# Rescheduling the second batch's shared-expert units in the layer 0 phase of a fused two-layer attention and MoE kernel

A Trainium2 kernel in Tile, reviewed for correctness before it was run.

## The reference

~~~python
import numpy as np
import jax
import jax.numpy as jnp
def _softmax(x, axis=-1):
    return jax.nn.softmax(x, axis=axis)
def _gelu(x):
    return jax.nn.gelu(x, approximate=True)
def _silu(x):
    return jax.nn.silu(x)
def _sigmoid(x):
    return jax.nn.sigmoid(x)
def _layernorm(x, axis=-1, eps=1e-05):
    m = jnp.mean(x, axis=axis, keepdims=True)
    v = jnp.var(x, axis=axis, keepdims=True)
    return (x - m) / jnp.sqrt(v + eps)
def _scatter_add(tgt, idx, src, axis=0):
    return tgt.at[idx].add(src)
def _segment_sum(src, seg, n):
    return jax.ops.segment_sum(src, seg, n)
kernel_name = 'mk_prb_d2_jaxref_r8_89f004'
def setup_inputs(seed: int=0):
    np.random.seed(seed)
    _w = jnp.asarray
    def _L0_attn_setup():
        import jax, jax.numpy as jnp
        import numpy as np
        DIM = 128
        N_HEADS = 16
        HEAD_DIM = DIM // N_HEADS
        SCALE = HEAD_DIM ** (-0.5)
        key = jax.random.key(seed)
        kx, kq, kk, kv = jax.random.split(key, 4)
        x = jax.random.normal(kx, (2, 256, DIM), dtype=jnp.float32)
        bv_q = jax.random.normal(kq, (N_HEADS, HEAD_DIM), dtype=jnp.float32) * 0.02
        bv_k = jax.random.normal(kk, (N_HEADS, HEAD_DIM), dtype=jnp.float32) * 0.02
        bv_v = jax.random.normal(kv, (N_HEADS, HEAD_DIM), dtype=jnp.float32) * 0.02
        return {'x': x, 'bv_q': bv_q, 'bv_k': bv_k, 'bv_v': bv_v}
    _L0_attn_in = _L0_attn_setup()
    def _L0_ffn_setup():
        import jax, jax.numpy as jnp
        import numpy as np
        DIM = 128
        INTER = 64
        E = 32
        TOPK = 4
        GROUPS = 8
        TOPK_GROUPS = 4
        SHARED_INTER = 2 * INTER
        ROUTE_SCALE = 1.0
        B, S = (8, 512)
        def _gate(xf, gw, gb):
            T = xf.shape[0]
            scores = jax.nn.softmax((xf @ gw + gb).astype(jnp.float32), axis=-1)
            original_scores = scores
            scores_g = scores.reshape(T, GROUPS, E // GROUPS)
            group_scores = jnp.sum(jax.lax.top_k(scores_g, 2)[0], axis=-1)
            gidx = jax.lax.top_k(group_scores, TOPK_GROUPS)[1]
            keep = jnp.zeros((T, GROUPS), bool).at[jnp.arange(T)[:, None], gidx].set(True)
            masked = jnp.where(keep[:, :, None], scores_g, -jnp.inf).reshape(T, E)
            indices = jax.lax.top_k(masked, TOPK)[1]
            weights = jnp.take_along_axis(original_scores, indices, axis=1) * ROUTE_SCALE
            return (weights.astype(xf.dtype), indices)
        key = jax.random.key(seed)
        ks = jax.random.split(key, 16)
        def xav(k, shape):
            fan_in, fan_out = (shape[-2], shape[-1])
            lim = np.sqrt(6.0 / (fan_in + fan_out))
            return jax.random.uniform(k, shape, jnp.float32, -lim, lim)
        return {'x': jax.random.normal(ks[0], (B, S, DIM), jnp.float32), 'gw': xav(ks[1], (DIM, E)), 'gb': jnp.zeros((E,), jnp.float32), 'w1': xav(ks[2], (E, DIM, INTER)), 'b1': jnp.zeros((E, INTER), jnp.float32), 'w3': xav(ks[3], (E, DIM, INTER)), 'b3': jnp.zeros((E, INTER), jnp.float32), 'w2': xav(ks[4], (E, INTER, DIM)), 'b2': jnp.zeros((E, DIM), jnp.float32), 'sw1': xav(ks[5], (DIM, SHARED_INTER)), 'sb1': jnp.zeros((SHARED_INTER,), jnp.float32), 'sw3': xav(ks[6], (DIM, SHARED_INTER)), 'sb3': jnp.zeros((SHARED_INTER,), jnp.float32), 'sw2': xav(ks[7], (SHARED_INTER, DIM)), 'sb2': jnp.zeros((DIM,), jnp.float32)}
    _L0_ffn_in = _L0_ffn_setup()
    def _L1_attn_setup():
        import jax, jax.numpy as jnp
        import numpy as np
        N_HEAD = 16
        POS_EMB_RADIUS = 128
        EMB = 128
        key = jax.random.key(seed)
        ks = jax.random.split(key, 6)
        B, S, E = (2, 256, EMB)
        hd = E // N_HEAD
        x = jax.random.normal(ks[0], (B, S, E), dtype=jnp.float32)
        pos_emb_k = jax.random.normal(ks[1], (2 * POS_EMB_RADIUS, hd), dtype=jnp.float32) * 0.02
        scale = 1.0 / np.sqrt(E)
        Wq = jax.random.normal(ks[2], (E, E), dtype=jnp.float32) * scale
        Wk = jax.random.normal(ks[3], (E, E), dtype=jnp.float32) * scale
        Wv = jax.random.normal(ks[4], (E, E), dtype=jnp.float32) * scale
        Wproj = jax.random.normal(ks[5], (E, E), dtype=jnp.float32) * scale
        return {'x': x, 'pos_emb_k': pos_emb_k, 'Wq': Wq, 'Wk': Wk, 'Wv': Wv, 'Wproj': Wproj}
    _L1_attn_in = _L1_attn_setup()
    def _L1_ffn_setup():
        import jax, jax.numpy as jnp
        import numpy as np
        E = 16
        K = 4
        G = 4
        TG = 2
        NS = 2
        H = 128
        I = 176
        SCALE = 1.0
        def _gate(x2d, gate_w, gate_bias):
            T = x2d.shape[0]
            logits = x2d.astype(jnp.float32) @ gate_w.astype(jnp.float32).T
            scores = jax.nn.sigmoid(logits)
            sfc = scores + gate_bias[None, :]
            grp = sfc.reshape(T, G, E // G)
            top2, _ = jax.lax.top_k(grp, 2)
            group_scores = top2.sum(-1)
            _, gidx = jax.lax.top_k(group_scores, TG)
            gmask = jnp.zeros((T, G), sfc.dtype).at[jnp.arange(T)[:, None], gidx].set(1.0)
            smask = jnp.repeat(gmask, E // G, axis=1) > 0
            tmp = jnp.where(smask, sfc, 0.0)
            _, topk_idx = jax.lax.top_k(tmp, K)
            topk_w = jnp.take_along_axis(scores, topk_idx, axis=1)
            topk_w = topk_w / (topk_w.sum(-1, keepdims=True) + 1e-20)
            return (topk_idx, topk_w * SCALE)
        key = jax.random.key(seed)
        ks = jax.random.split(key, 8)
        bound = 1.0 / np.sqrt(H)
        return {'hidden_states': jax.random.normal(ks[0], (1, 128, H), jnp.float32), 'gate_w': jax.random.uniform(ks[1], (E, H), jnp.float32, -bound, bound), 'gate_bias': jnp.zeros((E,), jnp.float32), 'gate_proj': jax.random.normal(ks[2], (E, I, H), jnp.float32) * 0.02, 'up_proj': jax.random.normal(ks[3], (E, I, H), jnp.float32) * 0.02, 'down_proj': jax.random.normal(ks[4], (E, H, I), jnp.float32) * 0.02, 'shared_gate_w': jax.random.normal(ks[5], (I * NS, H), jnp.float32) * 0.02, 'shared_up_w': jax.random.normal(ks[6], (I * NS, H), jnp.float32) * 0.02, 'shared_down_w': jax.random.normal(ks[7], (H, I * NS), jnp.float32) * 0.02}
    _L1_ffn_in = _L1_ffn_setup()
    _d = {'L0_attn_x': _L0_attn_in['x'], 'L0_attn_bv_q': _L0_attn_in['bv_q'], 'L0_attn_bv_k': _L0_attn_in['bv_k'], 'L0_attn_bv_v': _L0_attn_in['bv_v'], 'L0_ffn_gw': _L0_ffn_in['gw'], 'L0_ffn_gb': _L0_ffn_in['gb'], 'L0_ffn_w1': _L0_ffn_in['w1'], 'L0_ffn_b1': _L0_ffn_in['b1'], 'L0_ffn_w3': _L0_ffn_in['w3'], 'L0_ffn_b3': _L0_ffn_in['b3'], 'L0_ffn_w2': _L0_ffn_in['w2'], 'L0_ffn_b2': _L0_ffn_in['b2'], 'L0_ffn_sw1': _L0_ffn_in['sw1'], 'L0_ffn_sb1': _L0_ffn_in['sb1'], 'L0_ffn_sw3': _L0_ffn_in['sw3'], 'L0_ffn_sb3': _L0_ffn_in['sb3'], 'L0_ffn_sw2': _L0_ffn_in['sw2'], 'L0_ffn_sb2': _L0_ffn_in['sb2'], 'L1_attn_pos_emb_k': _L1_attn_in['pos_emb_k'], 'L1_attn_Wq': _L1_attn_in['Wq'], 'L1_attn_Wk': _L1_attn_in['Wk'], 'L1_attn_Wv': _L1_attn_in['Wv'], 'L1_attn_Wproj': _L1_attn_in['Wproj'], 'L1_ffn_gate_w': _L1_ffn_in['gate_w'], 'L1_ffn_gate_bias': _L1_ffn_in['gate_bias'], 'L1_ffn_gate_proj': _L1_ffn_in['gate_proj'], 'L1_ffn_up_proj': _L1_ffn_in['up_proj'], 'L1_ffn_down_proj': _L1_ffn_in['down_proj'], 'L1_ffn_shared_gate_w': _L1_ffn_in['shared_gate_w'], 'L1_ffn_shared_up_w': _L1_ffn_in['shared_up_w'], 'L1_ffn_shared_down_w': _L1_ffn_in['shared_down_w']}
    _x0 = _d['L0_attn_x']
    _d['L0_attn_x'] = jax.random.normal(jax.random.fold_in(jax.random.key(seed), 1), (2, 1024, 128), dtype=_x0.dtype)
    del _x0
    return _d
def reference(L0_attn_x, L0_attn_bv_q, L0_attn_bv_k, L0_attn_bv_v, L0_ffn_gw, L0_ffn_gb, L0_ffn_w1, L0_ffn_b1, L0_ffn_w3, L0_ffn_b3, L0_ffn_w2, L0_ffn_b2, L0_ffn_sw1, L0_ffn_sb1, L0_ffn_sw3, L0_ffn_sb3, L0_ffn_sw2, L0_ffn_sb2, L1_attn_pos_emb_k, L1_attn_Wq, L1_attn_Wk, L1_attn_Wv, L1_attn_Wproj, L1_ffn_gate_w, L1_ffn_gate_bias, L1_ffn_gate_proj, L1_ffn_up_proj, L1_ffn_down_proj, L1_ffn_shared_gate_w, L1_ffn_shared_up_w, L1_ffn_shared_down_w):
    def _L0_attn_ref(x, bv_q, bv_k, bv_v):
        import jax, jax.numpy as jnp
        import numpy as np
        DIM = 128
        N_HEADS = 16
        HEAD_DIM = DIM // N_HEADS
        SCALE = HEAD_DIM ** (-0.5)
        B, T, D = x.shape
        H, HD = (N_HEADS, HEAD_DIM)
        x_h = x.reshape(B, T, H, HD)
        Q = x_h * jnp.sign(bv_q)
        K = x_h * jnp.sign(bv_k)
        V = x_h * jnp.sign(bv_v)
        scores = jnp.einsum('bqhd,bkhd->bhqk', Q, K) * SCALE
        causal = jnp.tril(jnp.ones((T, T), dtype=bool))
        attn = jnp.where(causal, jax.nn.sigmoid(scores * 4.0), 0.0)
        out = jnp.einsum('bhqk,bkhd->bqhd', attn, V)
        return out.reshape(B, T, D)
    def _L0_ffn_ref(x, gw, gb, w1, b1, w3, b3, w2, b2, sw1, sb1, sw3, sb3, sw2, sb2):
        import jax, jax.numpy as jnp
        import numpy as np
        DIM = 128
        INTER = 64
        E = 32
        TOPK = 4
        GROUPS = 8
        TOPK_GROUPS = 4
        SHARED_INTER = 2 * INTER
        ROUTE_SCALE = 1.0
        B, S = (8, 512)
        def _gate(xf, gw, gb):
            T = xf.shape[0]
            scores = jax.nn.softmax((xf @ gw + gb).astype(jnp.float32), axis=-1)
            original_scores = scores
            scores_g = scores.reshape(T, GROUPS, E // GROUPS)
            group_scores = jnp.sum(jax.lax.top_k(scores_g, 2)[0], axis=-1)
            gidx = jax.lax.top_k(group_scores, TOPK_GROUPS)[1]
            keep = jnp.zeros((T, GROUPS), bool).at[jnp.arange(T)[:, None], gidx].set(True)
            masked = jnp.where(keep[:, :, None], scores_g, -jnp.inf).reshape(T, E)
            indices = jax.lax.top_k(masked, TOPK)[1]
            weights = jnp.take_along_axis(original_scores, indices, axis=1) * ROUTE_SCALE
            return (weights.astype(xf.dtype), indices)
        shape = x.shape
        xf = x.reshape(-1, DIM)
        T = xf.shape[0]
        weights, indices = _gate(xf, gw, gb)
        cw = jnp.zeros((T, E), xf.dtype).at[jnp.arange(T)[:, None], indices].add(weights)
        def body(y, p):
            w1e, b1e, w3e, b3e, w2e, b2e, we = p
            h = jax.nn.silu(xf @ w1e + b1e) * (xf @ w3e + b3e)
            return (y + we[:, None] * (h @ w2e + b2e), None)
        y0 = jnp.zeros_like(xf)
        y, _ = jax.lax.scan(body, y0, (w1, b1, w3, b3, w2, b2, cw.T))
        z = jax.nn.silu(xf @ sw1 + sb1) * (xf @ sw3 + sb3) @ sw2 + sb2
        return (y + z).reshape(shape)
    def _L1_attn_ref(x, pos_emb_k, Wq, Wk, Wv, Wproj):
        import jax, jax.numpy as jnp
        import numpy as np
        N_HEAD = 16
        POS_EMB_RADIUS = 128
        EMB = 128
        B, S, E = x.shape
        H = N_HEAD
        hd = E // H
        r = POS_EMB_RADIUS
        P = 2 * r
        q = (x @ Wq.T).reshape(B, S, H, hd).transpose(0, 2, 1, 3)
        k = (x @ Wk.T).reshape(B, S, H, hd).transpose(0, 2, 1, 3)
        v = (x @ Wv.T).reshape(B, S, H, hd).transpose(0, 2, 1, 3)
        att_rel_pos = jnp.einsum('bhsd,pd->bhsp', q, pos_emb_k)
        ar = jnp.arange(S)
        att_idxs = jnp.clip(ar[None, :] - ar[:, None], -r, r - 1) % P
        att_pos = att_rel_pos[:, :, ar[:, None], att_idxs]
        attn_val = jnp.einsum('bhqd,bhkd->bhqk', q, k)
        attn_scale = 1.0 / jnp.sqrt(jnp.asarray(hd, x.dtype))
        att = jax.nn.softmax((attn_val + att_pos) * attn_scale, axis=-1)
        y = jnp.einsum('bhqk,bhkd->bhqd', att, v)
        y = y.transpose(0, 2, 1, 3).reshape(B, S, E)
        return y @ Wproj.T
    def _L1_ffn_ref(hidden_states, gate_w, gate_bias, gate_proj, up_proj, down_proj, shared_gate_w, shared_up_w, shared_down_w):
        import jax, jax.numpy as jnp
        import numpy as np
        E = 16
        K = 4
        G = 4
        TG = 2
        NS = 2
        H = 128
        I = 176
        SCALE = 1.0
        def _gate(x2d, gate_w, gate_bias):
            T = x2d.shape[0]
            logits = x2d.astype(jnp.float32) @ gate_w.astype(jnp.float32).T
            scores = jax.nn.sigmoid(logits)
            sfc = scores + gate_bias[None, :]
            grp = sfc.reshape(T, G, E // G)
            top2, _ = jax.lax.top_k(grp, 2)
            group_scores = top2.sum(-1)
            _, gidx = jax.lax.top_k(group_scores, TG)
            gmask = jnp.zeros((T, G), sfc.dtype).at[jnp.arange(T)[:, None], gidx].set(1.0)
            smask = jnp.repeat(gmask, E // G, axis=1) > 0
            tmp = jnp.where(smask, sfc, 0.0)
            _, topk_idx = jax.lax.top_k(tmp, K)
            topk_w = jnp.take_along_axis(scores, topk_idx, axis=1)
            topk_w = topk_w / (topk_w.sum(-1, keepdims=True) + 1e-20)
            return (topk_idx, topk_w * SCALE)
        orig_shape = hidden_states.shape
        x = hidden_states.reshape(-1, H)
        topk_idx, topk_w = _gate(x, gate_w, gate_bias)
        combine_w = (jax.nn.one_hot(topk_idx, E, dtype=x.dtype) * topk_w[..., None]).sum(1)
        g = jnp.einsum('th,eih->tei', x, gate_proj)
        u = jnp.einsum('th,eih->tei', x, up_proj)
        act = jax.nn.silu(g) * u
        y = jnp.einsum('tei,ehi,te->th', act, down_proj, combine_w)
        sg = x @ shared_gate_w.T
        su = x @ shared_up_w.T
        y = y + jax.nn.silu(sg) * su @ shared_down_w.T
        return y.reshape(orig_shape)
    x = L0_attn_x
    xn = _layernorm(x, axis=-1)
    x = x + _L0_attn_ref(xn, L0_attn_bv_q, L0_attn_bv_k, L0_attn_bv_v) + _L0_ffn_ref(xn, L0_ffn_gw, L0_ffn_gb, L0_ffn_w1, L0_ffn_b1, L0_ffn_w3, L0_ffn_b3, L0_ffn_w2, L0_ffn_b2, L0_ffn_sw1, L0_ffn_sb1, L0_ffn_sw3, L0_ffn_sb3, L0_ffn_sw2, L0_ffn_sb2)
    xn = _layernorm(x, axis=-1)
    x = x + _L1_attn_ref(xn, L1_attn_pos_emb_k, L1_attn_Wq, L1_attn_Wk, L1_attn_Wv, L1_attn_Wproj) + _L1_ffn_ref(xn, L1_ffn_gate_w, L1_ffn_gate_bias, L1_ffn_gate_proj, L1_ffn_up_proj, L1_ffn_down_proj, L1_ffn_shared_gate_w, L1_ffn_shared_up_w, L1_ffn_shared_down_w)
    return x
_drawn_inputs = setup_inputs
def setup_inputs(seed=0):
    import zlib
    import numpy as np
    out = dict(_drawn_inputs(seed))
    spreads = {'L0_ffn_gb': (0.0, 0.8),
     'L0_ffn_b1': (0.0, 0.8),
     'L0_ffn_b3': (0.0, 0.8),
     'L0_ffn_b2': (0.0, 2.0),
     'L0_ffn_sb1': (0.0, 0.8),
     'L0_ffn_sb3': (0.0, 0.8),
     'L0_ffn_sb2': (0.0, 2.0),
     'L1_ffn_gate_bias': (0.0, 2.0)}
    factors = {'L0_ffn_gw': 8.0,
     'L0_ffn_w1': 8.0,
     'L0_ffn_w3': 8.0,
     'L0_ffn_w2': 8.0,
     'L0_ffn_sw1': 7.694,
     'L0_ffn_sw3': 7.25,
     'L0_ffn_sw2': 7.191,
     'L1_attn_pos_emb_k': 166.699,
     'L1_attn_Wq': 8.0,
     'L1_attn_Wk': 8.0,
     'L1_attn_Wv': 8.0,
     'L1_attn_Wproj': 8.0,
     'L1_ffn_gate_w': 64.0,
     'L1_ffn_gate_proj': 64.0,
     'L1_ffn_up_proj': 64.0,
     'L1_ffn_down_proj': 64.0,
     'L1_ffn_shared_gate_w': 36.647,
     'L1_ffn_shared_up_w': 32.846,
     'L1_ffn_shared_down_w': 32.949}
    for name, (base, spread) in spreads.items():
        noise = np.random.default_rng([zlib.crc32(name.encode()), seed]).standard_normal(out[name].shape)
        drawn = base * np.exp(spread * noise) if base else spread * noise
        out[name] = jnp.asarray(drawn.astype(out[name].dtype))
    for name, factor in factors.items():
        out[name] = (out[name] * factor).astype(out[name].dtype)
    return out
~~~

## The kernel before

This version deadlocked:

~~~text
DeadlockException: Deadlock detected!
Tile bx0_1887 (needed by I-1888, InstDMACopy from kernel.py::462) is waiting for a slot of tag 'bx0' (without tag= or offset=, a tile's tag is its name) of pool 'l0' (bufs=2); all of that tag's slots are held by bx0_1698, bx0_1798.
Tile qm_2768 (needed by I-2769, InstTensorScalarPtr from kernel.py::533) is waiting for a slot of tag 'qm' (without tag= or offset=, a tile's tag is its name) of pool 'l0' (bufs=2); all of that tag's slots are held by qm_1704, qm_2241.
Tile yT_1753 (needed by I-1755, InstTensorScalarPtr from kernel.py::292) is waiting for a slot of tag 'yT' (without tag= or offset=, a tile's tag is its name) of pool 'moe' (bufs=2); all of that tag's slots are held by yT_773, yT_820.
Tile turn_1772 (needed by I-1773, InstMatmult from kernel.py::473) is waiting for a slot of tag 'ffn' of pool 'ps_ffn0' (bufs=1); all of that tag's slots are held by ffn_1751.
Tile bw0_1877 (needed by I-1889, InstDMACopy from kernel.py::467) is waiting for a slot of tag 'bw0' (without tag= or offset=, a tile's tag is its name) of pool 'l0' (bufs=3); all of that tag's slots are held by bw0_1588, bw0_1688, bw0_1788.
If the tiles on a line above must be live at the same time, raise bufs= for their tag or give some of them another tag.
  line 1259, in kernel: with tile.TileContext(nc) as tc:
~~~

Parts that the change does not touch are left out, as marked.

~~~python
import math
from contextlib import ExitStack
from functools import partial
import concourse.bass as bass
import concourse.tile as tile
from concourse import mybir
from concourse.masks import make_identity
from concourse._compat import with_exitstack
F32 = mybir.dt.float32
AF = mybir.ActivationFunctionType
ALU = mybir.AluOpType
AX = mybir.AxisListType
PSUM = bass.MemoryType.PSUM
DRAM = bass.MemoryType.DRAM
P = 128
D = 128
B = 2
T = 1024
NT = T // P
TB = 512
NB = T // TB
H = 16
HD = D // H
NS = 4
NG = 4
EPS = 1e-5
BIG = 3.0e38
# ... lines 28 to 32 left out
WX = 4 * I1H + 2 * D
NBLK = (B * T * K1 + E1 * (P - 1)) // P
NTT = B * NT
NBLK0 = -(-((T * K0 + E0 * (P - 1)) // P) // 4) * 4
NQ0 = NBLK0 // 4
W = 512
NEAR = 3 * P
RAD = 128
@with_exitstack
def fused_layers_kernel(ctx: ExitStack, tc: tile.TileContext, a: dict, out: bass.AP):
    nc = tc.nc
    const = ctx.enter_context(tc.tile_pool(name="const", bufs=1))
    l1w = ctx.enter_context(tc.tile_pool(name="w1pool", bufs=1, side="right"))
    moe_pool = tc.tile_pool(name="moe", bufs=2, side="right")
    moe = moe_pool.__enter__()
    dram = ctx.enter_context(tc.tile_pool(name="dram", bufs=1, space=DRAM))
    psum = {}
    def psum_pools(n_big, n_acc, n_ffn, n_sm):
        held = ExitStack()
        for name, n in (("big", n_big), ("acc", n_acc), ("ffn", n_ffn), ("sm", n_sm)):
            if n:
                psum[name] = held.enter_context(tc.tile_pool(name=f"ps_{name}{n_sm}", bufs=n, space=PSUM))
        return held
    def big():
        return psum["big"].tile([P, 2, TB], F32, tag="big", name="big")
    def acc():
        return psum["acc"].tile([P, TB], F32, tag="acc", name="acc")
    def small():
        if "sm" not in psum:
            return big()[:, 0, :]
        return psum["sm"].tile([P, TB], F32, tag="sm", name="sm")
# ... lines 64 to 66 left out
    early = ctx.enter_context(tc.tile_pool(name="early", bufs=1))
    l0_pool = tc.tile_pool(name="l0", bufs=1)
    l0 = l0_pool.__enter__()
    def load(pool, name, shape, src=None):
        t = pool.tile(shape, F32, tag=name, name=name, bufs=1)
# ... lines 72 to 75 left out
    xs = [l0.tile([P, NT, D], F32, tag=f"x{b}", name=f"x{b}") for b in range(B)]
# ... lines 77 to 96 left out
    sdw = moe.tile([P, 3, D], F32, tag="sdw", name="sdw", bufs=1)
# ... lines 98 to 103 left out
    pos = const.tile([P, 2 * RAD], F32, tag="pos", name="pos")
    for m in range(H):
        nc.sync.dma_start(pos[m * HD:(m + 1) * HD, :], a["posT"])
    ident = const.tile([P, P], F32, tag="ident", name="ident")
    make_identity(nc, ident)
    mask = const.tile([P, NS], F32, tag="mask", name="mask")
# ... lines 110 to 112 left out
    def sign(src, name):
        pos_ = const.tile([P, 1], F32, tag=name + "p", name=name + "p")
        neg_ = const.tile([P, 1], F32, tag=name + "n", name=name + "n")
        sg = const.tile([P, 1], F32, tag=name + "s", name=name + "s")
# ... lines 117 to 121 left out
    sqk = const.tile([P, 1], F32, tag="sqk", name="sqk")
    nc.vector.tensor_mul(sqk, sq, sk)
    mqk = const.tile([P, NS], F32, tag="mqk", name="mqk")
    nc.vector.tensor_scalar(mqk, mask, sqk, None, ALU.mult)
    msv = const.tile([P, NS], F32, tag="msv", name="msv")
    nc.vector.tensor_scalar(msv, mask, sv, None, ALU.mult)
    posd = const.tile([P, 2 * RAD], F32, tag="posd", name="posd")
# ... lines 129 to 132 left out
    is_aux = const.tile([P, NS], F32, tag="is_aux", name="is_aux")
    not_aux = const.tile([P, NS], F32, tag="not_aux", name="not_aux")
    pick = const.tile([P, D], F32, tag="pick", name="pick")
# ... lines 136 to 143 left out
    k_add = const.tile([P, 2, NS], F32, tag="k_add", name="k_add")
    for i, col in enumerate((lo_col, hi_col)):
        nc.vector.tensor_scalar(k_add[:, i, :], not_aux, col, None, ALU.mult)
        nc.vector.tensor_add(k_add[:, i, :], k_add[:, i, :], is_aux)
    rev = const.tile([P, E0], F32, tag="rev", name="rev")
    nc.gpsimd.iota(rev, [[-1, E0]], base=E0, channel_multiplier=0,
                   allow_small_or_imprecise_dtypes=True)
    ahead = l1w.tile([P, P], F32, tag="ahead", name="ahead")
    ones = l1w.tile([P, P], F32, tag="ones", name="ones")
# ... lines 153 to 155 left out
    lower = l1w.tile([P, E1, E1], F32, tag="lower", name="lower")
# ... lines 157 to 159 left out
    filled = l1w.tile([P, NTT], F32, tag="filled", name="filled")
    nc.gpsimd.iota(filled, [[P, NTT]], base=0, channel_multiplier=0, allow_small_or_imprecise_dtypes=True)
    block_no = l1w.tile([P, NBLK], F32, tag="block_no", name="block_no")
    nc.gpsimd.iota(block_no, [[1, NBLK]], base=0, channel_multiplier=0, allow_small_or_imprecise_dtypes=True)
    zeros = const.tile([P, D], F32, tag="zeros", name="zeros")
    nc.gpsimd.memset(zeros, 0.0)
    twice = l0.tile([M0, 2], F32, tag="twice", name="twice")
    nc.gpsimd.iota(twice, [[1, 2]], base=0, channel_multiplier=2, allow_small_or_imprecise_dtypes=True)
    def layernorm(x, xn, pool):
        st = pool.tile([P, NT, 6], F32, tag="ln_st", name="ln_st")
        mv = pool.tile([P, NT, 2], F32, tag="ln_mv", name="ln_mv")
# ... lines 171 to 173 left out
        var = pool.tile([P, NT], F32, tag="ln_var", name="ln_var")
        root = pool.tile([P, NT], F32, tag="ln_root", name="ln_root")
        t = pool.tile([P, NT], F32, tag="ln_t", name="ln_t")
        rstd = pool.tile([P, NT], F32, tag="ln_rstd", name="ln_rstd")
# ... lines 178 to 202 left out
    def top_k(work, n_rows, n, k, pool, tag, each=None):
        picked = None if each else pool.tile([P, n_rows, n], F32, tag=tag + "p", name=tag + "p")
        best = pool.tile([P, n_rows], F32, tag=tag + "b", name=tag + "b")
        eq = pool.tile([P, n_rows, n], F32, tag=tag + "e", name=tag + "e")
        order = rev[:, E0 - n:E0].unsqueeze(1).to_broadcast([P, n_rows, n])
        for j in range(k):
# ... lines 209 to 218 left out
            else:
                one = pool.tile([P, n_rows, n], F32, tag=tag + "o", name=tag + "o")
# ... lines 221 to 226 left out
    def top_groups(sc, n, g, k, pool, tag):
        v = sc.rearrange("p t (g m) -> p (t g) m", g=g)
        names = ["hi", "lo", "hj", "lj"]
        t = {m: pool.tile([P, NT * g], F32, tag=tag + m, name=tag + m) for m in names}
# ... lines 231 to 239 left out
        gs = pool.tile([P, NT, g], F32, tag=tag + "gs", name=tag + "gs")
# ... lines 241 to 254 left out
    def ffn_block(parts, xT, yT, bias_mm, out_bias):
        held = {}
        for i, part in enumerate(parts):
            units.append((part, xT, held, i == 0, i == len(parts) - 1, yT, bias_mm, out_bias))
    def open_unit():
# ... lines 260 to 263 left out
        sg = moe.tile([P, TB], F32, tag="sg", name="sg")
        t = moe.tile([P, TB], F32, tag="t", name="t")
        h = moe.tile([P, TB], F32, tag="h", name="h", bufs=3)
# ... lines 267 to 277 left out
    def close_unit():
# ... lines 279 to 282 left out
        if first:
            held["y"] = psum["ffn"].tile([P, TB], F32, tag="ffn", name="ffn")
# ... lines 285 to 294 left out
    slots_x = dram.tile([NBLK * P, D], F32, tag="slots_x", name="slots_x")
    wx = dram.tile([E1 * P, WX], F32, tag="wx", name="wx")
    slots_y = dram.tile([NBLK * P, D], F32, tag="slots_y", name="slots_y")
    wx0 = dram.tile([E0 * P, 3 * P], F32, tag="wx0", name="wx0")
    slots0_x = [dram.tile([NBLK0 * P, D], F32, tag=f"slots0_x{b}", name=f"slots0_x{b}") for b in range(B)]
    slots0_y = [dram.tile([NBLK0 * P, D], F32, tag=f"slots0_y{b}", name=f"slots0_y{b}") for b in range(B)]
# ... lines 301 to 315 left out
    def paced(d):
        tc.add_manual_dep(d.ins, last_exp["name"], mybir.DependencyInfo(
            mybir.DependencyClass.Sync, mybir.DependencyReason.SCHED_ONLY), reason="pace")
    def normed0(b):
        xn0[b] = l0.tile([P, T], F32, tag=f"xn{b}", name=f"xn{b}")
        layernorm(xs[b], xn0[b], l0)
    def turned0(b):
        xT0[b] = l0.tile([P, T], F32, tag=f"xT{b}", name=f"xT{b}")
        transpose_tokens(xn0[b], xT0[b])
    cw_of = {}
    def gate0(b):
        ps = gate_logits(xT0[b], gw, E0)
        sc = l0.tile([P, NT, E0], F32, tag="sc", name="sc")
        red = l0.tile([P, NT], F32, tag="red", name="red")
        work = cw_of[b] = l0.tile([P, NT, E0], F32, tag="work", name="work")
# ... lines 331 to 336 left out
        nc.vector.tensor_tensor(sc, sc, spread(red, E0), ALU.mult)
        keep = yield from top_groups(sc, E0, G0, KG0, l0, "g0")
        drop = l0.tile([P, NT, G0], F32, tag="drop", name="drop")
        nc.vector.tensor_scalar(drop, keep, -1.0, BIG, ALU.add, ALU.mult)
# ... lines 341 to 356 left out
    chosen0 = [l0.tile([P, NT, E0], F32, tag=f"chosen0{j}", name=f"chosen0{j}") for j in range(K0)]
    some0 = l0.tile([P, NT, E0], F32, tag="some0", name="some0")
    share0 = [moe.tile([P, NT, K0], F32, tag=f"share0{b}", name=f"share0{b}", bufs=1) for b in range(B)]
    slot0 = [moe.tile([P, NT, K0], U32, tag=f"slot0{b}", name=f"slot0{b}", bufs=1) for b in range(B)]
    row0 = [l0.tile([1, NBLK0], U32, tag=f"row0{b}", name=f"row0{b}") for b in range(B)]
    bias0 = [l0.tile([P, 2, NBLK0 // 2], F32, tag=f"bias0{b}", name=f"bias0{b}") for b in range(B)]
    def turned_biases():
        t = l0.tile([M0, 2, P], F32, tag="b13", name="b13")
        ps = quads(small())
        for i, bias in enumerate((b1, b3)):
            nc.tensor.transpose(ps[0:M0, i, :], bias, ident)
        nc.vector.tensor_copy(t, ps[0:M0, 0:2, :])
        return t
    counted, hot = {}, {}
    def counted0(b):
        cwT0[b] = l0.tile([E0, T], F32, tag="cwT", name="cwT")
# ... lines 373 to 378 left out
        some = some0.rearrange("p t e -> p (t e)")
        for i, m in enumerate((ahead, ones)):
            nc.tensor.matmul(ps[:, i * NT * E0:(i + 1) * NT * E0], m, some, start=True, stop=True)
        counted[b] = l0.tile([P, 2, NT, E0], F32, tag="counted", name="counted")
        nc.vector.tensor_copy(counted[b].rearrange("p i t e -> p (i t e)"), ps)
    def sort0(b):
        yield
        rank, in_tile = (counted[b][:, i] for i in range(2))
        at = l0.tile([P, NT, E0], F32, tag="at0", name="at0")
        count = [l0.tile([P, E0], F32, tag=f"count{i}", name=f"count{i}") for i in range(4)]
# ... lines 389 to 412 left out
        slot = l0.tile([P, NT, K0], F32, tag="slot0f", name="slot0f")
# ... lines 414 to 418 left out
        row = l0.tile([P, NBLK0], F32, tag="row0f", name="row0f")
# ... lines 420 to 428 left out
        hot[b] = l0.tile([M0, 2, NBLK0], F32, tag="hot", name="hot")
# ... lines 430 to 453 left out
    def fetch0(g):
        b, i = divmod(g, NQ0)
        w = l0.tile([P, 4, 2 * P], F32, tag="bw0", name="bw0", bufs=3)
# ... lines 457 to 460 left out
        x = l0.tile([P, 4, P], F32, tag="bx0", name="bx0", bufs=2)
        d = nc.sync.dma_start(x, slots0_x[b][4 * i * P:4 * (i + 1) * P, :].rearrange("(i p) d -> p i d", p=P))
        for name in scatters0[b]:
            tc.add_manual_dep(d.ins, name, mybir.DependencyInfo(
                mybir.DependencyClass.Sync, mybir.DependencyReason.DATA), reason="any slot")
        for k, row in enumerate(rows):
            nc.sync.dma_start(w[:, k, :], wx0[bass.ds(row, P), k % 2 * P:(k % 2 + 2) * P])
        quad_w[g], quad_x[g] = w, x
    def turn0(g):
        ps = quads(psum["ffn"].tile([P, TB], F32, tag="ffn", name="turn"))
# ... lines 471 to 473 left out
        quad_xT[g] = l0.tile([P, 4, P], F32, tag="bxT0", name="bxT0")
        nc.vector.tensor_copy(quad_xT[g], ps)
    def hidden0(g):
        b, i0 = divmod(g, NQ0)
        ps = psum["ffn"].tile([P, TB], F32, tag="ffn", name="hidden").rearrange("p (m j c) -> p m j c", m=2, j=2)
# ... lines 479 to 485 left out
        sg = l0.tile([P, 2, P], F32, tag="bsg0", name="bsg0")
        quad_h[g] = l0.tile([P, 2, P], F32, tag="bh0", name="bh0", bufs=2)
# ... lines 488 to 493 left out
    def outputs0(g):
# ... lines 495 to 501 left out
        y = l0.tile([P, 4, P], F32, tag="by0", name="by0", bufs=2)
# ... lines 503 to 505 left out
    def gather0(b, i):
        t, j = i // K0, i % K0
        y = moe.tile([P, D], F32, tag="got0", name="got0", bufs=6)
# ... lines 509 to 517 left out
    def blocks0(b):
        parts = [(P, sw1, sw3, sw2, sb1, sb3)]
        def output(q):
            yT0[b, q] = moe.tile([P, TB], F32, tag="yT", name="yT")
# ... lines 522 to 528 left out
    def scores0(i):
        b, s, q, kt = steps0[i]
        if kt == q == 0:
            masked[b, s] = l0.tile([P, T], F32, tag="qm", name="qm", bufs=2)
            nc.vector.tensor_scalar(masked[b, s], xT0[b], mqk[:, s:s + 1], None, ALU.mult)
            if s == 0:
                attn0[b] = l0.tile([P, T], F32, tag="attn", name="attn", bufs=2)
# ... lines 536 to 543 left out
        at = l0.tile([P, NG, TB], F32, tag="at", name="at", bufs=2)
        for j, sc in enumerate(halves):
            e = nc.scalar.activation(
                at[:, 2 * j:2 * j + 2, off:TB], sc[:, :, off:TB], AF.Sigmoid, scale=4.0 / math.sqrt(HD)
# ... lines 548 to 573 left out
    def merged0(b):
        x2s[b] = const.tile([P, NT, D], F32, tag=f"x2{b}", name=f"x2{b}")
# ... lines 576 to 580 left out
    def normed1(b):
        xn1[b] = const.tile([P, T], F32, tag=f"xn1{b}", name="xn1")
        layernorm(x2s[b], xn1[b], moe)
    def turned1(b):
        xT1[b] = const.tile([P, T], F32, tag=f"xT1{b}", name=f"xT1{b}")
        transpose_tokens(xn1[b], xT1[b])
    chosen = [l1w.tile([P, NTT, E1], F32, tag=f"chosen{j}", name=f"chosen{j}") for j in range(K1)]
    share = l1w.tile([P, NTT, K1], F32, tag="share", name="share")
    def gate1(b):
        ps = gate_logits(xT1[b], gate_w, E1)
        sc = l1w.tile([P, NT, E1], F32, tag="sc", name="sc1")
        sf = l1w.tile([P, NT, E1], F32, tag="sf", name="sf1")
        red = l1w.tile([P, NT], F32, tag="red", name="red1")
# ... lines 594 to 610 left out
    slot_of = l1w.tile([P, NTT, K1], U32, tag="slot_of", name="slot_of")
    weight_row = l1w.tile([1, NBLK], U32, tag="weight_row", name="weight_row")
    def sort1():
        wide = [P, NTT, E1]
        some = l1w.tile(wide, F32, tag="some", name="some")
        at = l1w.tile(wide, F32, tag="at", name="at1")
        count = l1w.tile([P, 4, E1], F32, tag="count", name="count")
        n_tok, n_blk, start_, end_ = (count[:, i, :] for i in range(4))
        slot = l1w.tile([P, NTT, K1], F32, tag="slot", name="slot")
# ... lines 620 to 653 left out
        row = l1w.tile([P, NBLK], F32, tag="row", name="row")
# ... lines 655 to 688 left out
    def gather(i):
        t, j = i // K1, i % K1
        y = pools["late"].tile([P, D], F32, tag="got", name="got", bufs=6)
# ... lines 692 to 709 left out
    def fetch_w(i):
        if i >= NBLK:
            return
        if i % 6 < 4:
            t = const.tile([P, T], F32, tag=("xn10", "xn11", "xT10", "xT11")[i % 6], name="blockw")
# ... lines 715 to 725 left out
    def fetch_x(g):
# ... lines 727 to 729 left out
        if g < 2:
            t = quads(pools["late"].tile([P, TB], F32, tag=("x0", "yu")[g], name="bx"))
# ... lines 732 to 736 left out
        for name in scatters:
            tc.add_manual_dep(d.ins, name, mybir.DependencyInfo(
# ... lines 739 to 751 left out
    def hidden(i):
# ... lines 753 to 757 left out
        h = pools["late"].tile([P, 2, P], F32, tag="bh", name="bh", bufs=3)[0:I1H]
# ... lines 759 to 762 left out
    def outputs(i):
# ... lines 764 to 770 left out
        if i % 4 == n - 1:
            t = quads(pools["late"].tile([P, TB], F32, tag="yu", name="by"))
# ... lines 773 to 776 left out
    def experts():
        held["p"] = [pools["late"].tile([P, NG * TB], F32, tag="p", name="room", bufs=2) for _ in range(2)]
# ... lines 779 to 797 left out
    def blocks1(b):
# ... lines 799 to 802 left out
        def output(q):
            yT1[b, q] = moe.tile([P, TB], F32, tag="yT", name="yT")
# ... lines 805 to 809 left out
    LEAD = 10
# ... lines 811 to 813 left out
    N_BOUNCE = 10
    bounces = []
    def opened1():
        pools["l1"] = ctx.enter_context(tc.tile_pool(name="l1", bufs=1))
        for s in range(NS):
            for i in range(4):
                t = pools["l1"].tile([P, D], F32, tag=f"negmax{s}{i}", name=f"negmax{s}{i}")
                nc.gpsimd.memset(t, 0.0)
                negmax[s, i] = t
    def bounce_rows(i):
        t = dram.tile([NG, P, W], F32, tag=f"bounce{i}", name=f"bounce{i}")
# ... lines 825 to 834 left out
    def projections(b):
        qf = early.tile([P, T], F32, tag="qf", name="qf")
        kf = early.tile([P, T], F32, tag="kf", name="kf")
        v = early.tile([P, NT, D], F32, tag="vf", name="vf")
# ... lines 839 to 848 left out
                t = q * TB + i * P
                nc.tensor.matmul(ps[:, i, :], xT1[b][:, t:t + P], wv, start=True, stop=True)
            nc.scalar.copy(v[:, 4 * q:4 * q + 4, :], ps)
        full[b] = qf, kf, v
    def queries(b, s):
        qs = early.tile([P, T], F32, tag="qs", name="qs", bufs=2)
        nc.vector.tensor_scalar(qs, full[b][0], mask[:, s:s + 1], None, ALU.mult)
        head[b, s] = (qs,)
    def operands(b, s):
        l1 = pools["l1"]
        _, kf, v = full[b]
        ks = []
        for i, name in enumerate(("kls", "khs")):
            t = l1.tile([P, T], F32, tag=name, name=name, bufs=2)
            nc.gpsimd.tensor_scalar(t, kf, not_aux[:, s:s + 1], k_add[:, i, s:s + 1], ALU.mult, ALU.add)
            ks.append(t)
        vs = l1.tile([P, NT, D], F32, tag="vs", name="vs", bufs=2)
        nc.gpsimd.tensor_copy(vs, v)
        ones = vs.rearrange("p t (r c) -> p t r c", r=NG)[:, :, :, aux[s]:aux[s] + 1]
        nc.gpsimd.memset(ones, 1.0)
        head[b, s] += (*ks, vs)
    n_rel, bounce_of = [0], {}
    def by_position(n, pair):
        b, s, q = groups[n]
        qs = head[b, s][0]
        ps = [t.rearrange("p (j w) -> p j w", j=2) for t in four_banks()]
        for j in range(2):
            t = q * TB + (2 * pair + j) * P
            for r in range(NG):
                g = rows_of(r)
                nc.tensor.matmul(ps[r][:, j, :], qs[g, t:t + P], posd[g, :], start=True, stop=True)
        rel = early.tile([P, 2 * NG * NEAR], F32, tag="rel", name="rel")
        rel = rel.rearrange("p (j r w) -> p j r w", j=2, r=NG)
        for r in range(NG):
            nc.scalar.copy(rel[:, :, r, 0:2 * RAD], ps[r])
        for j in range(2):
            nc.vector.tensor_copy(
                rel[:, j, :, 2 * RAD:NEAR],
                rel[:, j, :, 2 * RAD - 1:2 * RAD].to_broadcast([P, NG, NEAR - 2 * RAD]),
            )
        for j in range(2):
            bounce = bounce_of[n, pair, j] = bounces[n_rel[0] % N_BOUNCE]
            n_rel[0] += 1
            nc.sync.dma_start(
                bounce[:, :, P - 1:P - 1 + NEAR].rearrange("r p w -> p r w"), rel[:, j, :, :]
            )
    def near_by(n, pair):
        for j in range(2):
            bounce = bounce_of.pop((n, pair, j))
            slot = (4 * n + 2 * pair + j) % 10
            t = pools["l1" if slot < 6 else "late"].tile([P, NG, NEAR], F32, tag=f"near{slot}", name="near")
            skew = bass.AP(bounce.tensor, bounce.offset + P - 1, [[W - 1, P], [P * W, NG], [1, NEAR]])
            nc.sync.dma_start(t, skew)
            near[n, 2 * pair + j] = t
    def positions(n, pair):
        by_position(n, pair)
        near_by(n, pair)
    def spans(lo, hi, cut):
        c = min(max(lo, cut), hi)
        return [(lo, c, 0)] * (lo < c) + [(c, hi, 1)] * (c < hi)
    maxima = {}
    def scan(n, i, half):
        b, s, q = groups[n]
        l1 = pools["l1"]
        qs, kl, kh, _ = head[b, s]
        qt = 4 * q + i
        ps = four_banks()
        lo, hi = 4 * half, 4 * half + 4
        for k0, k1, far in spans(lo, hi, qt + 2):
            for r in range(NG):
                g = rows_of(r)
                nc.tensor.matmul(
                    ps[r][:, (k0 - lo) * P:(k1 - lo) * P], qs[g, qt * P:(qt + 1) * P],
                    (kh if far else kl)[g, k0 * P:k1 * P], start=True, stop=True,
                )
        if half == 0:
            maxima[n, i] = l1.tile([P, NG, 4], F32, tag="maxima", name="maxima", bufs=3), []
        mx, used = maxima[n, i]
        n0, n1 = max(lo, qt - 1), min(hi, qt + 2)
        if n0 >= n1:
            pieces = [(lo, hi, False)]
        else:
            pieces = [(lo, n0, False)] * (lo < n0) + [(n0, n1, True)] + [(n1, hi, False)] * (n1 < hi)
        for k0, k1, close in pieces:
            slot = len(used)
            used.append(slot)
            for r in range(NG):
                part = ps[r][:, (k0 - lo) * P:(k1 - lo) * P]
                if close:
                    junk = l1.tile([P, NEAR], F32, tag="junk", name="junk")
                    w0 = (k0 - (qt - 1)) * P
                    nc.vector.tensor_tensor_reduce(
                        junk[:, 0:(k1 - k0) * P], part, near[n, i][:, r, w0:w0 + (k1 - k0) * P],
                        1.0, -BIG, ALU.add, ALU.max, mx[:, r, slot:slot + 1],
                    )
                else:
                    nc.vector.tensor_reduce(mx[:, r, slot:slot + 1], part, AX.X, ALU.max)
        if half == 1:
            out_ = negmax[s, i].rearrange("p (r c) -> p r c", r=NG)[:, :, aux[s]]
            nc.vector.tensor_reduce(out_, mx[:, :, 0:len(used)], AX.X, ALU.max, negate=True)
    def augment(n):
        b, s, q = groups[n]
        ps = small()
        for i in range(4):
            nc.tensor.matmul(
                ps[:, i * P:(i + 1) * P], negmax[s, i], ident, is_transpose=True, start=True, stop=True
            )
        t = pools["l1"].tile([P, TB], F32, tag="qa", name="qa", bufs=2)
        nc.vector.tensor_add(t, head[b, s][0][:, q * TB:(q + 1) * TB], ps)
        qa[n] = t
    def scores(n, kt):
        b, s, q = groups[n]
        _, kl, kh, _ = head[b, s]
        ps = [small() for _ in range(NG)]
        close = [i for i in range(4) if abs(4 * q + i - kt) <= 1]
        for r in range(NG):
            for i in close:
                w0 = (kt - (4 * q + i) + 1) * P
                nc.tensor.matmul(
                    ps[r][:, i * P:(i + 1) * P], near[n, i][:, r, w0:w0 + P], ident,
                    is_transpose=True, start=(i == close[0]), stop=False, skip_group_check=True,
                )
        cut = min(max(kt - 1 - 4 * q, 0), 4)
        parts = [(0, cut, kh)] * (cut > 0) + [(cut, 4, kl)] * (cut < 4)
        for m, (i0, i1, k) in enumerate(parts):
            for r in range(NG):
                g = rows_of(r)
                nc.tensor.matmul(
                    ps[r][:, i0 * P:i1 * P], k[g, kt * P:(kt + 1) * P], qa[n][g, i0 * P:i1 * P],
                    start=(m == 0 and not close), stop=(m == len(parts) - 1), skip_group_check=True,
                )
        p = pools["late"].tile([P, NG * TB], F32, tag="p", name="p", bufs=2)
        p = p.rearrange("p (r c) -> p r c", r=NG)
        for r in range(NG):
            e = nc.scalar.activation(p[:, r, :], ps[r], AF.Exp)
        last_exp["name"] = e.ins.name
        probs[n, kt] = p
    def values(n, kt, part):
        b, s, q = groups[n]
        vs = head[b, s][3]
        if kt == 0:
            yacc[n] = acc()
        y = yacc[n]
        for r in range(NG):
            nc.tensor.matmul(
                y[rows_of(r), part], vs[:, kt, rows_of(r)], probs[n, kt][:, r, part],
                start=(kt == 0), stop=(kt == NT - 1 and part.stop == TB),
            )
    def unload(n):
        b, s, q = groups[n]
        late = pools["late"]
        if s == q == 0:
            attn[b] = [late.tile([P, T], F32, tag=name, name=name) for name in ("attn1", "sums")]
        yu = late.tile([P, TB], F32, tag="yu", name="yu")
        nc.scalar.copy(yu, yacc[n])
        for dst, rows in zip(attn[b], (mask, is_aux)):
            keep_rows(nc.vector, dst[:, q * TB:(q + 1) * TB], yu, rows[:, s:s + 1], s == 0)
    def finish(b, q):
        y, sums = attn[b]
        for i in range(4):
            c = slice(q * TB + i * P, q * TB + (i + 1) * P)
            ps = small()
            nc.tensor.matmul(ps[:, 0:P], pick, sums[:, c], start=True, stop=True)
            inv = pools["late"].tile([P, P], F32, tag="inv", name="inv", bufs=2)
            nc.vector.reciprocal(inv, ps[:, 0:P])
            nc.vector.tensor_mul(y[:, c], y[:, c], inv)
    def project(b, q):
        y = attn[b][0]
        ps = quads(small())
        for i in range(4):
            c = slice(q * TB + i * P, q * TB + (i + 1) * P)
            nc.tensor.matmul(ps[:, i, :], y[:, c], wp, start=True, stop=True)
        x = x2s[b][:, 4 * q:4 * q + 4, :]
        nc.vector.tensor_add(x, x, ps)
        if b:
            result(b, q)
    begin = {}
    def at_step(t, f, *args):
        begin.setdefault(t, []).append((f, args))
    for n, (b, s, q) in enumerate(groups):
        t0 = 8 * n - LEAD
        if q == 0:
            if s == 0:
                at_step(t0 - 8, projections, b)
            at_step(t0 - 7, queries, b, s)
            at_step(t0 - 7, operands, b, s)
        for pair in range(2):
            at_step(8 * n - 15 + 5 * pair, positions, n, pair)
    b13 = turned_biases()
    N_ATT = len(steps0)
    extra = {}
    def at(c, f, *args, slot=0):
        extra.setdefault((c, slot), []).append((f, args))
    def one_part(gen):
        next(gen, None)
    QUADS = 43
    MID, END = 1, 2
    def every(c0, gen, per):
        for n in range(40):
            at(c0 + int(n / per), one_part, gen, slot=MID)
    for i in range(4):
        at(0, regroup0, i)
    for b, (g0, per, n0, s0) in enumerate(((0, 2, 14, 25), (26, 1.5, 44, 57))):
        at(max(g0 - 4, 0), normed0, b)
        at(max(g0 - 1, 0), turned0, b)
        every(g0, gate0(b), per)
        at(n0, counted0, b, slot=MID)
        every(n0 + 1, sort0(b), per)
        at(n0 + 2, blocks0, b)
        for q in range(NB):
            at(n0 + 2 + 2 * q, open_unit, slot=MID)
            at(n0 + 4 + 2 * q, close_unit, slot=END)
        at(s0, biased0, b, slot=MID)
        for i in range(NT * K0):
            at(s0 + i // 2, scatter0, b, i, slot=END)
        for i in range(NBLK0 // 8):
            at(2 * b * NBLK0 // 8, clear0, b, i)
        for i in range(NQ0):
            c = QUADS + 2 * (b * NQ0 + i)
            at(c - 2, fetch0, b * NQ0 + i, slot=END)
            at(c, turn0, b * NQ0 + i, slot=MID)
            at(c + 1, hidden0, b * NQ0 + i, slot=MID)
    for g in range(B * NQ0):
        extra[QUADS + 2 * g + 4, MID] = [(outputs0, (g,))] + extra.get((QUADS + 2 * g + 4, MID), [])
    for i in range(N_BOUNCE):
        at(20 + 2 * i, bounce_rows, i)
    for i in range(4):
        at(40 + 6 * i, regroup, i)
    for i in range(-(-NBLK // 4)):
        at(64 + i, clear, i)
    at(50, added0, 0)
    at(52, merged0, 0, slot=MID)
    GOT = (QUADS + 2 * NQ0 + 4, QUADS + 4 * NQ0 + 4)
    for i in range(NT * K0):
        at(GOT[0] + i // 2, gather0, 0, i, slot=END)
        at(GOT[0] + 2 + i // 2, gathered0, 0, i, slot=END)
        at(GOT[1] + i // 3, gather0, 1, i, slot=END)
        at(GOT[1] + 2 + i // 3, gathered0, 1, i, slot=END)
    at(98, normed1, 0)
    at(98, added0, 1)
    at(99, merged0, 1, slot=MID)
    at(101, turned1, 0, slot=MID)
    at(102, projections, 0, slot=MID)
    at(102, queries, 0, 0, slot=END)
    at(102, blocks1, 0)
    for i in range(4):
        at(103 + 2 * i, by_position, i // 2, i % 2, slot=END)
    for c in (104, 106, 108, 114, 117, 120):
        at(c, open_unit, slot=MID)
        at(c + 2, close_unit, slot=END)
    at(110, lambda: l0_pool.__exit__(None, None, None))
    at(110, opened1)
    for n, pair in ((0, 0), (0, 1), (1, 0)):
        at(110, near_by, n, pair)
    at(110, operands, 0, 0)
    for m in range(LEAD):
        at(113 + m, scan, m // 8, m % 8 // 2, m % 2, slot=END)
    at(117, queries, 0, 1)
    at(117, operands, 0, 1)
    at(123, augment, 0)
    at(124, normed1, 1)
    at(127, turned1, 1, slot=MID)
    at(128, blocks1, 1)
    for c in range(128, 134):
        at(c, open_unit, slot=MID)
        at(c + 2, close_unit, slot=END)
    def events(c, slot):
        for f, args in extra.get((c, slot), ()):
            f(*args)
    with tc.manual_schedule(engines={mybir.EngineType.PE}):
        for c in range(max(extra)[0] + 1):
            events(c, 0)
            if c < N_ATT:
                scores0(c)
            events(c, MID)
            if 0 < c <= N_ATT:
                values0(c - 1)
            events(c, END)
            for entry in list(later):
                entry[0] -= 1
                if entry[0] < 0:
                    later.remove(entry)
                    entry[1](*entry[2])
        for _, f, args in later:
            f(*args)
    moe_pool.__exit__(None, None, None)
    banks.close()
    banks = psum_pools(0, 1, 0, 7)
    ctx.callback(banks.close)
    pools["late"] = ctx.enter_context(tc.tile_pool(name="late", bufs=1, side="right"))
    N_STEPS = 8 * len(groups)
    left, right, whole = slice(0, TB // 2), slice(TB // 2, TB), slice(0, TB)
    def is_near(t):
        if t >= N_STEPS:
            return False
        q = groups[t // 8][2]
        return any(abs(4 * q + i - t % 8) <= 1 for i in range(4))
    SORT, SCATTER, EXPERTS = 1, 33, 8 * len(groups) // B + 3
    aside = {}
    def beside(t, f, *args):
        aside.setdefault(t, []).append((f, args))
    def routing():
        for b in range(B):
            yield from gate1(b)
        yield from sort1()
    route = routing()
    def route_on(last=False):
        for _ in route:
            if not last:
                return
    for t in range(SORT, SCATTER - 1):
        for i in range(1 + t % 2):
            beside(t, route_on)
    beside(SCATTER - 1, route_on, True)
    for i in range(NTT * K1):
        beside(SCATTER + i // 2, scatter, i)
        beside(EXPERTS + 1 + 3 * i // 4, gather, i)
        beside(EXPERTS + 4 + 3 * i // 4, gathered, i)
    for i in range(4):
        beside(EXPERTS - 2, fetch_w, i)
    for g in range(2):
        beside(EXPERTS - 1, fetch_x, g)
    with tc.manual_schedule(engines={mybir.EngineType.PE}):
        near_by(1, 1)
        for t in range(N_STEPS + 1):
            if t == EXPERTS:
                values((t - 1) // 8, (t - 1) % 8, whole)
                experts()
            before = begin.get(t, ())
            for f, args in before:
                if f is not positions:
                    f(*args)
            if t < N_STEPS:
                scores(t // 8, t % 8)
            n, kt = (t - 1) // 8, (t - 1) % 8
            halved = 0 < kt and t != EXPERTS and t + 1 < N_STEPS and not is_near(t + 1) and not before
            if t and t != EXPERTS:
                values(n, kt, left if halved else whole)
            m = t + LEAD
            if m < N_STEPS:
                scan(m // 8, m % 8 // 2, m % 2)
            if halved:
                values(n, kt, right)
            for f, args in before:
                if f is positions:
                    f(*args)
            if (t + 2) % 8 == 0 and t + 2 < N_STEPS:
                augment((t + 2) // 8)
            for f, args in aside.get(t, ()):
                f(*args)
            n, k = (t - 9) // 8, (t - 9) % 8
            if t >= 9 and k == 0:
                unload(n)
            b, s, q = groups[min(max(n, 0), len(groups) - 1)]
            if t >= 9 and s == NS - 1 and n < len(groups):
                if k == 2:
                    finish(b, q)
                if k == 4:
                    project(b, q)
        unload(len(groups) - 1)
        finish(*groups[-1][::2])
        project(*groups[-1][::2])
def kernel(**inputs):
    import numpy as np
    import concourse.bacc as bacc
    from concourse.bass_utils import run_bass_kernel_spmd
    g = {k: np.asarray(v) for k, v in inputs.items()}
    f0, f1 = "L0_ffn_", "L1_ffn_"
    laid = {
        "x": g["L0_attn_x"],
        "bv_q": g["L0_attn_bv_q"].reshape(D, 1),
        "bv_k": g["L0_attn_bv_k"].reshape(D, 1),
        "bv_v": g["L0_attn_bv_v"].reshape(D, 1),
        "gw": g[f0 + "gw"],
        "gb": g[f0 + "gb"],
        "w1": g[f0 + "w1"].transpose(1, 0, 2).reshape(D, E0 * I0),
        "b1": g[f0 + "b1"].reshape(M0, P).T,
        "w3": g[f0 + "w3"].transpose(1, 0, 2).reshape(D, E0 * I0),
        "b3": g[f0 + "b3"].reshape(M0, P).T,
        "w2": g[f0 + "w2"].reshape(E0 * I0, D),
        "b2": g[f0 + "b2"],
        "sw1": g[f0 + "sw1"],
        "sb1": g[f0 + "sb1"].reshape(P, 1),
        "sw3": g[f0 + "sw3"],
        "sb3": g[f0 + "sb3"].reshape(P, 1),
        "sw2": g[f0 + "sw2"],
        "sb2": g[f0 + "sb2"].reshape(P, 1),
        "posT": g["L1_attn_pos_emb_k"].T,
        "wq": g["L1_attn_Wq"].T,
        "wk": g["L1_attn_Wk"].T,
        "wv": g["L1_attn_Wv"].T,
        "wp": g["L1_attn_Wproj"].T,
        "gate_w": g[f1 + "gate_w"].T,
        "gate_b": g[f1 + "gate_bias"],
        "gproj": g[f1 + "gate_proj"].reshape(E1 * I1, D).T,
        "uproj": g[f1 + "up_proj"].reshape(E1 * I1, D).T,
        "dproj": g[f1 + "down_proj"].transpose(0, 2, 1).reshape(E1 * I1, D),
        "sgw": g[f1 + "shared_gate_w"].T,
        "suw": g[f1 + "shared_up_w"].T,
        "sdw": g[f1 + "shared_down_w"].T,
    }
    nc = bacc.Bacc("TRN2", target_bir_lowering=False, num_devices=1)
    arrays, args = {}, {}
    for name, v in laid.items():
        v = np.ascontiguousarray(v)
        arrays[f"in_{name}_dram"] = v
        args[name] = nc.dram_tensor(
            f"in_{name}_dram", v.shape, mybir.dt.from_np(v.dtype), kind="ExternalInput"
        ).ap()
    out = nc.dram_tensor("out_0_dram", (B, T, D), F32, kind="ExternalOutput").ap()
    with tile.TileContext(nc) as tc:
        fused_layers_kernel(tc, args, out)
    r = run_bass_kernel_spmd(nc, [arrays], core_ids=[0])
    return r.results[0]["out_0_dram"]
~~~

## The change

Layer 0 is issued as a hand-paced list of steps, with TensorE in program order and side work attached to numbered steps. The change gives the shared-expert FFN units their own start step `u0`, where they used to start two steps after the routing count at `n0`. Batch 0 keeps step 16. Batch 1 moves from step 46 to step 54, so that its outputs are written after batch 0's have been merged, while its sort and scatter stay early enough to feed the expert blocks.

~~~diff
--- before.py
+++ after.py
@@ -1047,18 +1047,18 @@
         for n in range(40):
             at(c0 + int(n / per), one_part, gen, slot=MID)
     for i in range(4):
         at(0, regroup0, i)
-    for b, (g0, per, n0, s0) in enumerate(((0, 2, 14, 25), (26, 1.5, 44, 57))):
+    for b, (g0, per, n0, u0, s0) in enumerate(((0, 2, 14, 16, 25), (26, 1.5, 44, 54, 57))):
         at(max(g0 - 4, 0), normed0, b)
         at(max(g0 - 1, 0), turned0, b)
         every(g0, gate0(b), per)
         at(n0, counted0, b, slot=MID)
         every(n0 + 1, sort0(b), per)
-        at(n0 + 2, blocks0, b)
+        at(u0, blocks0, b)
         for q in range(NB):
-            at(n0 + 2 + 2 * q, open_unit, slot=MID)
-            at(n0 + 4 + 2 * q, close_unit, slot=END)
+            at(u0 + 2 * q, open_unit, slot=MID)
+            at(u0 + 2 + 2 * q, close_unit, slot=END)
         at(s0, biased0, b, slot=MID)
         for i in range(NT * K0):
             at(s0 + i // 2, scatter0, b, i, slot=END)
         for i in range(NBLK0 // 8):
~~~

## The check

The check is the build for the chip, then a run in the instruction-level simulator with its race detector on. The run must end, and the outputs must be finite and agree with the reference within bounds. The ways it can end:

A. it passes
B. a data race: two accesses to the same memory (SBUF, PSUM or DRAM) that nothing orders, a PSUM bank conflict among them
C. a semaphore race: a wait that different increments can meet, or an increment or clear that is not ordered with a wait and can change what the wait sees
D. deadlock or hang: instructions wait on each other for ever, whether the build finds the cycle, the simulator stops, or the run times out
E. NaN or inf turns up in an output or on the way
F. wrong values: finite, but they differ from the reference by more than the check allows
G. a read of memory that was never written or still holds another tile's data, or an access out of bounds
H. the build refuses the kernel: no space, an operand or instruction that the hardware rules do not allow, or a check of the builder such as low-precision accumulation
I. the chip stops the program with an error

## The review, before the run

**The cycle being removed.** `yT` has two slots, held by batch 0's two outputs. Before, batch 1's units opened at 46 and 48 and closed at 48 and 50.

- The close at 48 END allocated `ffn_1751` (the `ffn` tag has one buffer), and its evacuation had to write `yT_1753`.
- The next `ffn` user on TensorE is `turn0(3)` at step 43+6 = 49.
- Batch 0's `yT` tiles are consumed by `added0` at 50 and `merged0` at 52 MID. TensorE is in order, so the merge sat behind the stuck turn.
- The other reported waits (`bx0`, `bw0`, `qm`) follow from a stopped TensorE.

**After.** Batch 1 opens at 54 and 56 and closes at 56 END and 58 END. Both closes follow `at(50, added0, 0)` and `at(52, merged0, 0, slot=MID)`. Nothing visible makes that merge wait on work after step 56. Batch 0's attention ends with `values0(47)`, issued at step 48. The two new `yT` tiles are read by `added0(1)` at 98 and `merged0(1)` at 99. The next `yT` first write is the three-part unit closing at 110, so two slots suffice.

**The `ffn` bank.** Turns run at 43+2g, hidden passes at 44+2g, both MID. The new closes are at even steps, END, after `hidden0(6)` and `hidden0(7)`, the same parity as before. Each tile is evacuated before the next user needs it. The old report names the turn at 49, not the `outputs0(1)` ahead of it, as the `ffn` waiter, so `outputs0` appears to use another bank. That matters at 106–110, where a layer 1 unit holds `ffn` while `outputs0(31)` runs at 109. The last hidden pass is at 106 MID, before the 106 END close.

**Operands of the moved units.**
- `xT0[1]` has its own tag and is needed by attention until step 95 anyway.
- `cwT` has one slot. Batch 1's copy is made at 44, has no visible later claimant, and can live to 58.
- `blocks0` runs in slot 0 of step 54, before `open_unit` in MID, so the queue is filled. At most two units are open, against `h` with `bufs=3`.

**Quad pipeline.** NBLK0 = 64 and NQ0 = 16.
- `bw0`: `outputs0(g)` at 47+2g MID frees a slot for `fetch0(g+3)` at 47+2g END.
- `bx0`: `turn0(g)` at 43+2g precedes `fetch0(g+2)` at 45+2g.
- `bh0`: `hidden0(g+2)` at 48+2g follows `outputs0(g)` at 47+2g.
- Scatters for batch 1 run 57–72; its first fetch is at 73, so `scatters0[1]` is complete.
- Gathers start at 79 and 111; the last outputs they need are at 77 and 109.
- `l0` closes at 110, after the last outputs.

**Routing generators.** Batch 1 gets 29 calls of `gate0` up to step 44 and 20 of `sort0` up to step 57; batch 0 gets 30 and 22. If the generators needed more, later consumers would use unfinished routing data. Their bodies are partly left out. Tracing already reached the end in the previous version, so `hot[1]`, which `biased0` presumably reads, existed. These numbers are unchanged.

**Numerics and races.** The arithmetic is unchanged; only issue order moves. Tile orders the moved instructions by their tiles, and no DRAM path is touched.

**Least trust.** The part after step 49 in this schedule, since the old build stopped there: a second slot cycle could have been hidden behind the first. The visible counts show none. Next is the tighter generator budget for batch 1.

Chances: A 70%, B 3%, C 1%, D 13%, E 2%, F 6%, G 2%, H 2%, I 1%.

Forecast: A

## The result

The version produced NaN or inf.

~~~text
NonfiniteError: dt.float32@sm_4908_set:[[512, 128], [1, 512]]_acted has 8 nonfinite elements, 0.01220703125%
~~~

## The repair

A later version passed the same check. Against the failing version:

~~~diff
--- before.py
+++ after.py
@@ -1099,19 +1099,19 @@
     at(110, lambda: l0_pool.__exit__(None, None, None))
     at(110, opened1)
     for n, pair in ((0, 0), (0, 1), (1, 0)):
         at(110, near_by, n, pair)
     at(110, operands, 0, 0)
     for m in range(LEAD):
         at(113 + m, scan, m // 8, m % 8 // 2, m % 2, slot=END)
     at(117, queries, 0, 1)
     at(117, operands, 0, 1)
-    at(123, augment, 0)
+    at(121, augment, 0)
     at(124, normed1, 1)
     at(127, turned1, 1, slot=MID)
     at(128, blocks1, 1)
     for c in range(128, 134):
         at(c, open_unit, slot=MID)
         at(c + 2, close_unit, slot=END)
     def events(c, slot):
         for f, args in extra.get((c, slot), ()):
             f(*args)
~~~

## Why

**The fault.** `augment(0)` is traced after a scan of group 1 has overwritten one of the four row-maximum tiles that it reads. The change under review does not touch these lines. They were already in the version that deadlocked at build, which was never simulated.

**The tiles.** `negmax[s, i]` is keyed by head set `s` and tile-in-group `i`, with no `q`. The definition of `groups` is left out, but its order shows. `queries` and `operands` are queued only where `q == 0`, and head set 1 is prepared by hand at step 117. That matches group 2, whose computed start is step -1. So groups 0 and 1 are q = 0 and q = 1 of `b = 0, s = 0`, and they share `negmax[0, 0..3]`.

**The order.** The lead-in is `at(113 + m, scan, m // 8, m % 8 // 2, m % 2, slot=END)` for m = 0 to 9.
- m = 0 to 7, steps 113 to 120: all scans of group 0. Each half-1 call writes one `negmax`; `scan(0, 3, 1)` at 120 is the last.
- m = 8, step 121: `scan(1, 0, 0)`, which writes no `negmax`.
- m = 9, step 122: `scan(1, 0, 1)`, which writes `negmax[0, 0]`.
- step 123: `augment(0)` reads `negmax[0, 0..3]`.

So `qa[0]` takes the shift for its first 128 columns from group 1. Query token p of group 0, for p below 128, gets minus the maximum of token 512 + p, instead of its own. Tile orders the reads after the writes as traced, so no race arises and the value is simply the wrong one.

**The message.** `scores(0, kt)` adds this shift through the auxiliary row of the keys and runs `nc.scalar.activation(p[:, r, :], ps[r], AF.Exp)` on a full [128, 512] `sm` tile, the shape in the message. A softmax shift normally cancels. But if a score exceeds the borrowed maximum by more than about 88.7, fp32 `exp` overflows. Eight of 65536 elements is the reported 0.01220703125%.

**The steady loop is right.** There `augment(k)` is called at t = 8k - 2, after scan number 8k + 8, which is `scan(k+1, 0, 0)`. Scan number 8k + 9, which would write, comes one step later. Only the hand-placed call for group 0 breaks this.

**The repair.** Its single changed line moves the call to `at(121, augment, 0)`. Slot 0 of step 121 comes after the last scan of group 0 (120 END) and before m = 8 and m = 9. Every `negmax` then holds group 0's own maxima. This is a cure: the right maxima are used and the exponent no longer exceeds zero beyond rounding. By the trace order, any place after 120 END and before 122 END would do (not run elsewhere than 121).

**The change under review.** Its `u0` rows did what they were for, since the build ended and the simulator ran. They neither cause nor affect the non-finite values.

**Not settled.** The message does not say which head, key tile or query columns overflowed, and `sm_4908` is not tied to a trip here. How wrong the other exponentials of those 128 query tokens became, for instance by underflow, is not shown.

## On a chip

Yes: the wrong maximum comes from the traced order of the code, so a chip would subtract the same wrong shift. The Trainium skill's page "ScalarE: Activation LUTs" describes `exp` as overflowing far in the positive range, and an infinity there would enter both the value sums and the softmax denominators; no chip run is shown.

## The review in hindsight

The review was right that the move to `u0` clears the deadlock; the build ended and the simulator ran. It went wrong in stopping at "Numerics and races. The arithmetic is unchanged; only issue order moves." That is true of the change, but the review took the unchanged lines as having given right values, though the previous version had deadlocked at build and had not been simulated.

It did distrust "The part after step 49 in this schedule", but only because "a second slot cycle could have been hidden behind the first". It counted slots there and did not follow values through steps 113 to 123. E got 2%.

The printed code shows the fault. `negmax[s, i]` carries no `q`, the lead-in's last scan falls at 113 + 9 = 122 and writes `negmax[0, 0]` for group 1, and `at(123, augment, 0)` reads it one step later. Comparing this with the loop's `if (t + 2) % 8 == 0`, where `augment` comes before that scan, would have exposed the mismatch.

## What to carry to other kernels

When a change removes a build-time deadlock, the version before it was never simulated, so check values in the untouched lines as well as slots in the moved ones. Where a software pipeline has a hand-written lead-in, list its producer and consumer steps beside those of the steady loop and confirm the same order. For a buffer whose key omits a loop index, find the first write of the next trip and confirm that every read of the current trip is traced before it: the framework keeps the traced order, even when that order delivers the wrong value.
